# A change to a kernel

A Trainium2 kernel in raw Bass for eight cores. Each change is traced through the code before it is run; then its result is given, and at the end why.

## The inputs

From the reference program:

~~~python
kernel_name = 'mk_rec_standalone_d1_rec_r8_054f4d'
~~~

The reference program's inputs, by name, type and shape, before any split over the cores:

~~~text
r_sequence_ids: int32 [1024, 200]
r_retrieved_indices: int32 [1024, 50]
L0_rec_item_embeddings: float32 [12500, 512]
L0_rec_W_rec: float32 [512, 512]
L0_rec_b_rec: float32 [512]
L0_rec_gate_W: float32 [512, 1024]
L0_rec_gate_b: float32 [512]
L0_rec_proj_W: float32 [12500, 512]
L0_rec_proj_b: float32 [12500]
~~~

## The kernel

This version passes the check below.

~~~python
from contextlib import ExitStack
import concourse.bass as bass
from concourse import mybir
ACT = mybir.ActivationFunctionType
ALU = mybir.AluOpType
F32 = mybir.dt.float32
F32R = mybir.dt.float32r
BF16 = mybir.dt.bfloat16
I32 = mybir.dt.int32
U16 = mybir.dt.uint16
U8 = mybir.dt.uint8
FP8 = mybir.dt.float8e5
P = 128
CORES = 8
BATCH, SEQ, TOPK, ITEMS, HID = 1024, 200, 50, 12500, 512
ROWS = BATCH // CORES
KT = HID // P
HI = -(-(ITEMS + 1) // P)
TILE_HIST, TILE_RETR = SEQ // 2, TOPK // 2
TILE_IDS = TILE_HIST + TILE_RETR
LO_WORDS, HI_WORDS = P // 2, HI // 2
RETR_WEIGHT = 256
FP8_ONE, FP8_RETR_WEIGHT = 0x3C, 0x5C
NO_ITEM = 63 << 8
SIDE, DUP = 4, 4
GROUP_ROWS = 4 * [24] + [16, 8, 4, 4]
GROUP_FIRST = [sum(GROUP_ROWS[:g]) for g in range(len(GROUP_ROWS))]
GROUPS, G = len(GROUP_ROWS), max(GROUP_ROWS)
ONEHOTS = 4
ACT_GROUPS = 4
TABLE_ROWS = 8
TABLE_SPANS = [(g, r, min(r + TABLE_ROWS, GROUP_FIRST[g] + GROUP_ROWS[g]))
               for g in range(GROUPS) for r in range(GROUP_FIRST[g], GROUP_FIRST[g] + GROUP_ROWS[g], TABLE_ROWS)]
TABLES = len(TABLE_SPANS)
TABLE_SLOTS = 3
WARM_UP, BETWEEN, KEEP_BUSY = 31, {0: 4, 1: 4, 2: 4}, 5
NCOL = 512
NBLK = -(-ITEMS // NCOL)
LAST_COLS = ITEMS - (NBLK - 1) * NCOL
BIAS_P, BIAS_N = 125, 100
QUARTERS = 4
QUARTER = P // QUARTERS
BIAS_COLS = NBLK // QUARTERS * NCOL + LAST_COLS
E_UNITS = HI // 2
W_UNITS = NBLK * KT // 2
UNITS = E_UNITS + W_UNITS
RAW, EXTRA, PARTS = 16, 8, 4
TAIL = 2
COUNT_AT = 2
BIAS_STORE, BIAS_LOAD = 20, 36
GATE_AFTER = RAW - 1
EARLY_SPLITS, SPLIT_AT = 1, 1
STAGE = 3
STORES = [sum(i % STAGE == s for i in list(range(NBLK // 2)) + [NBLK // 2 - 1, NBLK // 2]) for s in range(STAGE)]
assert NBLK % QUARTERS == 1 and ROWS == P and TILE_IDS <= P and HI % 2 == 0 and BIAS_P * BIAS_N == ITEMS and TAIL < PARTS
assert SEQ < RETR_WEIGHT and TOPK < RETR_WEIGHT
assert 4 * EXTRA * 2 * HID <= 2 * G * ONEHOTS * 2 * (LO_WORDS + HI_WORDS)
EARLY = (2 * 2 * G * ONEHOTS * (LO_WORDS + HI_WORDS) + 2 * (LO_WORDS + SIDE * HI_WORDS + P + DUP * 2 * ROWS)
         + (2 * 4 + 5 * 2) * 2 * ROWS + 2 * HI * ROWS)
SPARE = EARLY - 4 * (EXTRA * 2 * HID + STAGE * 2 * NCOL + 2 * HID + 5 * KT * ROWS) - 2 * BIAS_COLS
def group_tables(g):
    return [i for i in range(TABLES) if TABLE_SPANS[i][0] == g]
def block_cols(n):
    return NCOL if n < NBLK - 1 else LAST_COLS
def raw_slot(u):
    if u < E_UNITS:
        return u % RAW
    w = (u - E_UNITS) % (RAW + EXTRA)
    return RAW + w if w < EXTRA else (E_UNITS + w - EXTRA) % RAW
def raw_before(u):
    return next((v for v in range(u - 1, -1, -1) if raw_slot(v) == raw_slot(u)), None)
def raw_loads(u):
    return sum(raw_slot(v) == raw_slot(u) for v in range(u + 1))
def load_order():
    order, w = [], E_UNITS
    for u in range(E_UNITS):
        order.append(u)
        if u == GATE_AFTER:
            order.append("gate")
        if u >= RAW + 4 and u % 4 == 0 and w < E_UNITS + EXTRA:
            order.append(w)
            w += 1
    return order + list(range(w, UNITS))
def build(nc, ids, emb, w_rec, b_rec, w_gate, b_gate, w_proj, b_proj, out):
    bias_dram = nc.dram_tensor("bias_dram", (3, ITEMS), BF16, kind="Internal").ap()
    with ExitStack() as ctx:
        def sb(name, shape, dt, stack=ctx):
            return stack.enter_context(nc.sbuf_tensor(name, shape, dt))
        def sem(name):
            return ctx.enter_context(nc.semaphore(name))
        raw = sb("raw", [P, RAW, 2 * HID], F32)
        high = sb("high", [P, PARTS, 2 * HID], F32R)
        low = sb("low", [P, PARTS, 2 * HID], F32R)
        weight = sb("weight", [P, PARTS, 2, 2, ROWS], F32R)
        ident = sb("ident", [P, P], F32)
        ones = sb("ones", [P, P], BF16)
        brec_sb = sb("brec_sb", [P, KT], F32)
        bgate_sb = sb("bgate_sb", [P, KT], F32)
        bias_sb = sb("bias_sb", [P, BIAS_N], F32)
        bias_part = sb("bias_part", [P, 3, BIAS_N], BF16)
        row_i = sb("row_i", [P, 1], I32)
        is_hist = sb("is_hist", [P, 1], F32)
        is_retr = sb("is_retr", [P, 1], F32)
        wrap = sb("wrap", [P, 1], F32)
        bad_hist = sb("bad_hist", [P, 1], F32)
        word_factor = sb("word_factor", [P, 1], F32)
        word_shift = sb("word_shift", [P, 1], F32)
        length = sb("length", [P, 1], F32)
        recip = sb("recip", [P, 1], F32)
        sigmoid_out = sb("sigmoid_out", [P, 1], F32)
        with ExitStack() as early:
            lo_word = sb("lo_word", [P, ONEHOTS, 2 * G, LO_WORDS], U16, early)
            hi_word = sb("hi_word", [P, ONEHOTS, 2 * G // SIDE, HI_WORDS, SIDE], U16, early)
            lo_ramp = sb("lo_ramp", [P, LO_WORDS], U16, early)
            hi_ramp = sb("hi_ramp", [P, HI_WORDS, SIDE], U16, early)
            column = sb("column", [P, P], U16, early)
            lo_runs = sb("lo_runs", [P, 2 * ROWS, DUP], U16, early)
            raw_ids = sb("raw_ids", [P, 2 * ROWS], I32, early)
            from_end = sb("from_end", [P, 2 * ROWS], F32, early)
            no_item = sb("no_item", [P, 2 * ROWS], BF16, early)
            mask = sb("mask", [P, 2, ROWS], BF16, early)
            item = sb("item", [P, 2 * ROWS], U16, early)
            lo_id = sb("lo_id", [P, 2 * ROWS], U16, early)
            hi_id = sb("hi_id", [P, 2 * ROWS], U16, early)
            counts = sb("counts", [P, HI, ROWS], U16, early)
        with ExitStack() as later:
            raw_extra = sb("raw_extra", [P, EXTRA, 2 * HID], F32, later)
            bias_row = sb("bias_row", [P, BIAS_COLS], BF16, later)
            stage = sb("stage", [P, STAGE, 2 * NCOL], F32, later)
            pooled = sb("pooled", [P, HID], F32, later)
            retr = sb("retr", [P, HID], F32, later)
            pooled_t = sb("pooled_t", [P, KT, ROWS], F32, later)
            retr_t = sb("retr_t", [P, KT, ROWS], F32, later)
            user = sb("user", [P, KT, ROWS], F32, later)
            gate = sb("gate", [P, KT, ROWS], F32, later)
            mix = sb("mix", [P, KT, ROWS], F32, later)
            sb("spare", [P, SPARE // 4], F32, later)
            wgate_sb = sb("wgate_sb", [P, 2 * KT, HID], F32, later)
            wrec_sb = sb("wrec_sb", [P, KT, HID], F32, later)
        mix_high, mix_low = (weight[:, slot, :, :, :].rearrange("p t w b -> p (t w) b") for slot in (0, 1))
        psum = ctx.enter_context(nc.psum_tensor("psum", [P, 8, 512], F32))
        hist_sum, retr_sum = psum[:, 0, :], psum[:, 1, :]
        table = psum[:, 2:8, :].rearrange("p (s c) (d n) -> p s (c d) n", s=TABLE_SLOTS, d=TABLE_ROWS // 2)
        valid_count = psum[:, 2, 0:1]
        pooled_turn = psum[:, 2:4, 0:2 * P].rearrange("p h (k b) -> p h k b", k=2)
        retr_turn = psum[:, 4, :].rearrange("p (k b) -> p k b", k=KT)
        user_sum = [psum[:, bank, 0:ROWS] for bank in (5, 6, 7, 0)]
        gate_sum = [psum[:, bank, 0:ROWS] for bank in (1, 2, 3, 4)]
        logits = [psum[:, bank, 0:NCOL] for bank in (5, 6, 7, 0, 1, 2, 3, 4)]
        def raw_of(u):
            s = raw_slot(u)
            return raw[:, s, :] if s < RAW else raw_extra[:, s - RAW, :]
        def width(u):
            return 2 * HID if u < E_UNITS else 2 * block_cols((u - E_UNITS) // 2)
        def cols_of(g):
            return slice(2 * GROUP_FIRST[g], 2 * (GROUP_FIRST[g] + GROUP_ROWS[g]))
        def sets_of(g):
            return 2 * GROUP_ROWS[g] // SIDE
        lo_bytes = lo_word.rearrange("p s c w -> p (s c w)").bitcast(FP8)\
            .rearrange("p (s c v) -> p s c v", s=ONEHOTS, v=P)
        hi_bytes = hi_word.rearrange("p s h j r -> p (s h j r)").bitcast(FP8)\
            .rearrange("p (s h j r c) -> p s h j r c", s=ONEHOTS, h=2 * G // SIDE, r=SIDE, c=2)
        count_bytes = counts.bitcast(U8).rearrange("p h (b c) -> p h c b", c=2)
        ids_loaded = sem("ids_loaded")
        small_loaded = sem("small_loaded")
        raw_loaded = [sem(f"raw_loaded{s}") for s in range(RAW + EXTRA)]
        weights_loaded = sem("weights_loaded")
        bias_stored = sem("bias_stored")
        bias_loaded = sem("bias_loaded")
        stored = [sem(f"stored{s}") for s in range(STAGE)]
        ramps_ready = sem("ramps_ready")
        dve_step = sem("dve_step")
        mask_ready = sem("mask_ready")
        lo_split = sem("lo_split")
        lo_spread = sem("lo_spread")
        hi_compared = sem("hi_compared")
        lo_compared = sem("lo_compared")
        late_hi_ready = sem("late_hi_ready")
        hi_ready = sem("hi_ready")
        lo_ready = sem("lo_ready")
        table_ready = sem("table_ready")
        table_taken = sem("table_taken")
        count_ready = sem("count_ready")
        length_ready = sem("length_ready")
        bias_ready = sem("bias_ready")
        high_ready = sem("high_ready")
        low_ready = sem("low_ready")
        hist_weight_ready = sem("hist_weight_ready")
        retr_weight_ready = sem("retr_weight_ready")
        early_weight_ready = sem("early_weight_ready")
        unit_used = sem("unit_used")
        hist_done = sem("hist_done")
        pooled_ready = sem("pooled_ready")
        pooled_turned = sem("pooled_turned")
        pooled_t_ready = sem("pooled_t_ready")
        retr_ready = sem("retr_ready")
        retr_turned = sem("retr_turned")
        retr_t_ready = sem("retr_t_ready")
        user_done = sem("user_done")
        user_ready = sem("user_ready")
        gate_done = sem("gate_done")
        gate_ready = sem("gate_ready")
        mix_ready = sem("mix_ready")
        block_taken = sem("block_taken")
        block = ctx.enter_context(nc.Block())
        @block.sync
        def _(sp):
            def load_unit(u):
                before = raw_before(u)
                if before is not None:
                    sp.wait_ge(low_ready, before + 1)
                elif raw_slot(u) >= RAW:
                    sp.wait_ge(unit_used, 1)
                src = emb[u] if u < E_UNITS else w_proj[u - E_UNITS]
                sp.dma_start(raw_of(u)[:, 0:width(u)], src[:, 0:width(u)]).then_inc(raw_loaded[raw_slot(u)], 16)
            sp.dma_start(raw_ids[:, :], ids).then_inc(ids_loaded, 16)
            for step in load_order():
                if step == "gate":
                    sp.dma_start(wgate_sb[:, :, :], w_gate).then_inc(weights_loaded, 16)
                    sp.dma_start(wrec_sb[:, :, :], w_rec).then_inc(weights_loaded, 16)
                else:
                    load_unit(step)
                    if step == RAW - 1:
                        sp.dma_start(brec_sb[:, :], b_rec).then_inc(small_loaded, 16)
                        sp.dma_start(bgate_sb[:, :], b_gate).then_inc(small_loaded, 16)
                        sp.dma_start(bias_sb[0:BIAS_P, :], b_proj).then_inc(small_loaded, 16)
        @block.gpsimd
        def _(pool):
            nc.gpsimd.iota(row_i[:, :], pattern=[[0, 1]], base=0, channel_multiplier=1).then_inc(ramps_ready, 1)
            nc.gpsimd.memset(ones[:, :], 1.0).then_inc(ramps_ready, 1)
            nc.gpsimd.iota(hi_ramp[:, :, :], pattern=[[2 * P, HI_WORDS], [0, SIDE]], base=P,
                           channel_multiplier=0).then_inc(ramps_ready, 1)
            nc.gpsimd.iota(lo_ramp[:, :], pattern=[[2, LO_WORDS]], base=1, channel_multiplier=0)\
                .then_inc(ramps_ready, 1)
            nc.gpsimd.iota(column[:, :], pattern=[[1, P]], base=0, channel_multiplier=0).then_inc(ramps_ready, 1)
        @block.scalar
        def _(act):
            def spread_lo(cols):
                nc.scalar.activation(lo_runs[:, cols, :],
                                     lo_id[:, cols].unsqueeze(2).broadcast_to([P, cols.stop - cols.start, DUP]),
                                     ACT.Copy).then_inc(lo_spread, 1)
            def take_table(i):
                _, first, stop = TABLE_SPANS[i]
                act.wait_ge(table_ready, i + 1)
                nc.scalar.activation(
                    counts[:, :, first:stop],
                    table[:, i % TABLE_SLOTS, 0:stop - first, 0:HI].rearrange("p b h -> p h b"),
                    ACT.Copy).then_inc(table_taken, 1)
            def hi_onehots(g):
                act.wait_ge(hi_compared, g + 1)
                words = hi_word[:, g % ONEHOTS, 0:sets_of(g)]
                nc.scalar.activation(words, words, ACT.Relu, scale=word_factor[:, :], bias=word_shift[:, :])\
                    .then_inc(hi_ready, 1)
            def retr_weight(u):
                nc.scalar.activation(weight[:, u % PARTS, :, 1, :], count_bytes[:, 2 * u:2 * u + 2, 1, :],
                                     ACT.Copy).then_inc(retr_weight_ready, 1)
            def split_high(u):
                act.wait_ge(raw_loaded[raw_slot(u)], 16 * raw_loads(u))
                if u >= PARTS:
                    act.wait_ge(unit_used, u - PARTS + 1)
                nc.scalar.activation(high[:, u % PARTS, 0:width(u)], raw_of(u)[:, 0:width(u)],
                                     ACT.Copy).then_inc(high_ready, 1)
            def store_bias():
                act.wait_ge(bias_ready, 1)
                act.dma_start(bias_dram.rearrange("j (p n) -> p j n", p=BIAS_P),
                              bias_part[0:BIAS_P, :, :]).then_inc(bias_stored, 16)
            def load_bias():
                act.wait_ge(bias_stored, 16)
                whole = bias_dram[:, 0:(NBLK - 1) * NCOL].rearrange("j (n c) -> j n c", c=NCOL)
                for r in range(QUARTERS):
                    act.dma_start(bias_row[QUARTER * r:QUARTER * r + 3, 0:NBLK // QUARTERS * NCOL],
                                  whole[:, r::QUARTERS, :]).then_inc(bias_loaded, 16)
                act.dma_start(bias_row[0:3, NBLK // QUARTERS * NCOL:], bias_dram[:, (NBLK - 1) * NCOL:])\
                    .then_inc(bias_loaded, 16)
            def take_logits(n):
                s, half = n // 2 % STAGE, n % 2
                act.wait_ge(unit_used, E_UNITS + (n + 1) * KT // 2)
                if n // 2 >= STAGE and half == 0:
                    act.wait_ge(stored[s], 16 * (n // 2 // STAGE))
                nc.scalar.activation(stage[:, s, half * NCOL:half * NCOL + block_cols(n)], logits[n % 8][:, 0:block_cols(n)],
                                     ACT.Copy).then_inc(block_taken, 1)
            def store(first, blocks):
                s = first // 2 % STAGE
                act.wait_ge(block_taken, first + blocks)
                half, cols = first % 2, sum(block_cols(n) for n in range(first, first + blocks))
                act.dma_start(out[:, first * NCOL:first * NCOL + cols],
                              stage[:, s, half * NCOL:half * NCOL + cols]).then_inc(stored[s], 16)
            act.wait_ge(ramps_ready, 2)
            nc.scalar.activation(sigmoid_out[:, :], ones[:, 0:1], ACT.Sigmoid)
            act.wait_ge(lo_split, 1)
            spread_lo(cols_of(0))
            spread_lo(slice(cols_of(0).stop, 2 * ROWS))
            for g in range(GROUPS):
                if g < ACT_GROUPS:
                    hi_onehots(g)
                if g > 0:
                    for i in group_tables(g - 1):
                        take_table(i)
                if g == SPLIT_AT:
                    for u in range(EARLY_SPLITS):
                        split_high(u)
            for i in group_tables(GROUPS - 1):
                take_table(i)
            act.wait_ge(table_taken, TABLES)
            for u in range(E_UNITS):
                if u >= EARLY_SPLITS:
                    split_high(u)
                    retr_weight(u)
                if u == BIAS_STORE:
                    store_bias()
                if u == BIAS_LOAD:
                    load_bias()
            split_high(E_UNITS)
            split_high(E_UNITS + 1)
            for half in range(2):
                act.wait_ge(pooled_turned, half + 1)
                nc.scalar.activation(pooled_t[:, 2 * half:2 * half + 2, :], pooled_turn[:, half, :, :],
                                     ACT.Copy).then_inc(pooled_t_ready, 1)
            act.wait_ge(unit_used, E_UNITS)
            nc.scalar.activation(retr[:, :], retr_sum, ACT.Copy, scale=1.0 / TOPK).then_inc(retr_ready, 1)
            act.wait_ge(small_loaded, 48)
            for o in range(KT):
                act.wait_ge(user_done, o + 1)
                nc.scalar.activation(user[:, o, :], user_sum[o], ACT.Identity,
                                     bias=brec_sb[:, o:o + 1]).then_inc(user_ready, 1)
                if o == 1:
                    act.wait_ge(retr_turned, 1)
                    nc.scalar.activation(retr_t[:, :, :], retr_turn, ACT.Copy).then_inc(retr_t_ready, 1)
            split_high(E_UNITS + 2)
            split_high(E_UNITS + 3)
            for o in range(KT):
                act.wait_ge(gate_done, o + 1)
                nc.scalar.activation(gate[:, o, :], gate_sum[o], ACT.Sigmoid,
                                     bias=bgate_sb[:, o:o + 1]).then_inc(gate_ready, 1)
            for n in range(NBLK):
                for w in (2 * n + PARTS, 2 * n + PARTS + 1):
                    if w < W_UNITS:
                        split_high(E_UNITS + w)
                    if w == 2 * n + PARTS and n >= 2 and n % 2 == 0 and n < NBLK - 1:
                        store(n - 2, 2)
                take_logits(n)
                if n >= NBLK - 3:
                    store(n, 1)
            for s in range(STAGE):
                act.wait_ge(stored[s], 16 * STORES[s])
        @block.vector
        def _(dve):
            steps = [0]
            def then(ins):
                steps[0] += 1
                ins.then_inc(dve_step, 1)
                dve.wait_ge(dve_step, steps[0])
            def find_items():
                dve.wait_ge(ids_loaded, 16)
                nc.vector.tensor_scalar(from_end[:, :], raw_ids[:, :], 0.0, wrap[:, :], ALU.is_lt, ALU.mult)\
                    .then_inc(dve_step, 1)
                nc.vector.tensor_scalar(no_item[:, :], raw_ids[:, :], 0.0, bad_hist[:, :], ALU.is_equal, ALU.mult)
                steps[0] += 1
                dve.wait_ge(dve_step, steps[0])
                then(nc.vector.scalar_tensor_tensor(raw_ids[:, :], raw_ids[:, :], is_retr[:, :], from_end[:, :],
                                                    ALU.add, ALU.add))
                then(nc.vector.scalar_tensor_tensor(item[:, :], raw_ids[:, :], float(ITEMS), no_item[:, :],
                                                    ALU.min, ALU.max))
            def split_items():
                nc.vector.tensor_scalar(lo_id[:, :], item[:, :], P - 1, None, ALU.bitwise_and).then_inc(lo_split, 1)
                then(nc.vector.tensor_scalar(hi_id[:, :], item[:, :], -P & 0x3FFF, None, ALU.bitwise_and))
            def count_ids():
                nc.vector.tensor_scalar(mask[:, :, :].rearrange("p t (s r) -> p s t r", r=SIDE),
                                        raw_ids[:, :].rearrange("p (s t r) -> p s t r", t=2, r=SIDE),
                                        0.0, None, ALU.not_equal).then_inc(mask_ready, 1)
            def compare_hi(g):
                if g >= ONEHOTS:
                    dve.wait_ge(table_ready, group_tables(g - ONEHOTS)[-1] + 1)
                shape = [P, sets_of(g), HI_WORDS, SIDE]
                ids = hi_id[:, cols_of(g)].rearrange("p (s r) -> p s r", r=SIDE)
                nc.vector.tensor_tensor(hi_word[:, g % ONEHOTS, 0:sets_of(g)],
                                        hi_ramp[:, :, :].unsqueeze(1).broadcast_to(shape),
                                        ids.unsqueeze(2).broadcast_to(shape), ALU.bitwise_xor)\
                    .then_inc(hi_compared, 1)
            def compare_lo(g):
                dve.wait_ge(lo_spread, 1 if g == 0 else 2)
                cols = cols_of(g)
                shape = [P, cols.stop - cols.start, LO_WORDS // DUP, DUP]
                nc.vector.tensor_tensor(
                    lo_word[:, g % ONEHOTS, 0:cols.stop - cols.start, :].rearrange("p c (a b) -> p c a b", b=DUP),
                    lo_ramp[:, :].rearrange("p (a b) -> p a b", b=DUP).unsqueeze(1).broadcast_to(shape),
                    lo_runs[:, cols, :].unsqueeze(2).broadcast_to(shape), ALU.bitwise_xor).then_inc(lo_compared, 1)
            def hi_onehots(g):
                dve.wait_ge(hi_compared, g + 1)
                words = hi_word[:, g % ONEHOTS, 0:sets_of(g)]
                nc.vector.tensor_scalar(words, words, word_factor[:, :], word_shift[:, :], ALU.mult, ALU.add)\
                    .then_inc(late_hi_ready, 1)
            def lo_onehots(g):
                dve.wait_ge(lo_compared, g + 1)
                words = lo_word[:, g % ONEHOTS, 0:2 * GROUP_ROWS[g], :]
                nc.vector.tensor_scalar(words, words, float(-255 * FP8_ONE), float(FP8_ONE << 8), ALU.mult, ALU.add)\
                    .then_inc(lo_ready, 1)
            def hist_weight(u):
                if u >= PARTS:
                    dve.wait_ge(high_ready, u + 1)
                nc.vector.tensor_copy(weight[:, u % PARTS, :, 0, :], count_bytes[:, 2 * u:2 * u + 2, 0, :])\
                    .then_inc(hist_weight_ready, 1)
            def split_low(u):
                dve.wait_ge(high_ready, u + 1)
                nc.vector.tensor_tensor(low[:, u % PARTS, 0:width(u)], raw_of(u)[:, 0:width(u)],
                                        high[:, u % PARTS, 0:width(u)].bitcast(F32), ALU.subtract)\
                    .then_inc(low_ready, 1)
            def split_bias():
                dve.wait_ge(small_loaded, 48)
                whole, parts = bias_sb[0:BIAS_P, :], bias_part[0:BIAS_P, :, :]
                then(nc.vector.tensor_copy(parts[:, 0, :], whole))
                then(nc.vector.tensor_tensor(whole, whole, parts[:, 0, :], ALU.subtract))
                then(nc.vector.tensor_copy(parts[:, 1, :], whole))
                then(nc.vector.tensor_tensor(whole, whole, parts[:, 1, :], ALU.subtract))
                nc.vector.tensor_copy(parts[:, 2, :], whole).then_inc(bias_ready, 1)
            dve.wait_ge(ramps_ready, 1)
            then(nc.vector.tensor_scalar(is_hist[:, :], row_i[:, :], float(TILE_HIST), None, ALU.is_lt))
            then(nc.vector.tensor_scalar(wrap[:, :], is_hist[:, :], float(-ITEMS), float(ITEMS), ALU.mult, ALU.add))
            nc.vector.tensor_scalar(is_retr[:, :], is_hist[:, :], -1.0, 1.0, ALU.mult, ALU.add)
            nc.vector.tensor_scalar(bad_hist[:, :], is_hist[:, :], float(NO_ITEM), None, ALU.mult)
            then(nc.vector.tensor_scalar(word_shift[:, :], is_hist[:, :], float((FP8_ONE - FP8_RETR_WEIGHT) << 8),
                                         float(FP8_RETR_WEIGHT << 8), ALU.mult, ALU.add))
            then(nc.vector.tensor_scalar(word_factor[:, :], word_shift[:, :], -255 / 256 / P, None, ALU.mult))
            find_items()
            split_items()
            dve.wait_ge(ramps_ready, 4)
            compare_hi(0)
            for g in range(GROUPS):
                compare_lo(g)
                if g >= ACT_GROUPS:
                    hi_onehots(g)
                if g + 1 < GROUPS:
                    compare_hi(g + 1)
                lo_onehots(g)
            for u in range(EARLY_SPLITS):
                split_low(u)
            dve.wait_ge(table_taken, TABLES)
            for u in range(E_UNITS):
                hist_weight(u)
                if u < EARLY_SPLITS:
                    nc.vector.tensor_copy(weight[:, u % PARTS, :, 1, :], count_bytes[:, 2 * u:2 * u + 2, 1, :])\
                        .then_inc(early_weight_ready, 1)
                else:
                    split_low(u)
                if u == COUNT_AT:
                    count_ids()
                    dve.wait_ge(ramps_ready, 5)
                    nc.vector.tensor_tensor(ident[:, :], column[:, :], row_i[:, :].broadcast_to([P, P]),
                                            ALU.is_equal)
                if u == COUNT_AT + 4:
                    dve.wait_ge(count_ready, 1)
                    then(nc.vector.tensor_scalar(length[:, :], valid_count, 1.0, None, ALU.max))
                    nc.vector.reciprocal(recip[:, :], length[:, :]).then_inc(length_ready, 1)
                if u == BIAS_STORE - 4:
                    split_bias()
            split_low(E_UNITS)
            split_low(E_UNITS + 1)
            dve.wait_ge(hist_done, 1)
            dve.wait_ge(length_ready, 1)
            for half in range(2):
                cols = slice(half * HID // 2, (half + 1) * HID // 2)
                nc.vector.tensor_scalar(pooled[:, cols], hist_sum[:, cols], recip[:, :], None, ALU.mult)\
                    .then_inc(pooled_ready, 1)
            dve.wait_ge(retr_t_ready, 1)
            for o in range(KT):
                dve.wait_ge(user_ready, o + 1)
                nc.vector.tensor_tensor(mix[:, o, :], user[:, o, :], retr_t[:, o, :], ALU.subtract)\
                    .then_inc(dve_step, 1)
            steps[0] += KT
            split_low(E_UNITS + 2)
            split_low(E_UNITS + 3)
            dve.wait_ge(dve_step, steps[0])
            for o in range(KT):
                dve.wait_ge(gate_ready, o + 1)
                then(nc.vector.tensor_tensor(mix[:, o, :], mix[:, o, :], gate[:, o, :], ALU.mult))
                then(nc.vector.tensor_tensor(mix[:, o, :], mix[:, o, :], retr_t[:, o, :], ALU.add))
                then(nc.vector.tensor_copy(mix_high[:, o, :], mix[:, o, :]))
                nc.vector.tensor_tensor(mix_low[:, o, :], mix[:, o, :], mix_high[:, o, :].bitcast(F32),
                                        ALU.subtract).then_inc(mix_ready, 1)
            for u in range(E_UNITS + PARTS, UNITS):
                split_low(u)
        @block.tensor
        def _(pe):
            def make_tables(g):
                pe.wait_ge(lo_ready, g + 1)
                if g < ACT_GROUPS:
                    pe.wait_ge(hi_ready, g + 1)
                else:
                    pe.wait_ge(late_hi_ready, g - ACT_GROUPS + 1)
                for i in group_tables(g):
                    if i >= TABLE_SLOTS:
                        pe.wait_ge(table_taken, i - TABLE_SLOTS + 1)
                    for row in range(*TABLE_SPANS[i][1:]):
                        b, j = row - GROUP_FIRST[g], row - TABLE_SPANS[i][1]
                        for t in range(2):
                            half, r = 2 * (b // SIDE) + t, b % SIDE
                            last = nc.tensor.matmul(table[:, i % TABLE_SLOTS, j, 0:HI],
                                                    lo_bytes[0:TILE_IDS, g % ONEHOTS, half * SIDE + r, :],
                                                    hi_bytes[0:TILE_IDS, g % ONEHOTS, half, :, r, :],
                                                    start=t == 0, stop=t == 1)
                    last.then_inc(table_ready, 1)
            def sum_unit(u, which):
                if which == 1:
                    if u < EARLY_SPLITS:
                        pe.wait_ge(early_weight_ready, u + 1)
                    else:
                        pe.wait_ge(retr_weight_ready, u - EARLY_SPLITS + 1)
                to = (hist_sum, retr_sum)[which]
                for t in range(2):
                    tile = 2 * u + t
                    for part in (high, low):
                        last = nc.tensor.matmul(
                            to, weight[:, u % PARTS, t, which, :],
                            part[:, u % PARTS, t * HID:(t + 1) * HID],
                            start=tile == 0 and part is high, stop=tile == HI - 1 and part is low)
                return last
            def add_bias(first):
                for n in range(first, min(first + QUARTERS, NBLK)):
                    if n >= len(logits):
                        pe.wait_ge(block_taken, n - len(logits) + 1)
                    rows = slice(QUARTER * (n % QUARTERS), QUARTER * (n % QUARTERS) + 3)
                    col = n // QUARTERS * NCOL
                    nc.tensor.matmul(logits[n % 8][:, 0:block_cols(n)], ones[rows, :],
                                     bias_row[rows, col:col + block_cols(n)], start=True, stop=False)
            def keep_busy(times):
                for _ in range(times):
                    nc.tensor.matmul(hist_sum.rearrange("p (a b) -> p a b", b=P), ones[:, :],
                                     ones[:, :].unsqueeze(1).broadcast_to([P, HID // P, P]), start=True, stop=True)
            pe.wait_ge(ramps_ready, 2)
            keep_busy(WARM_UP)
            for g in range(GROUPS):
                make_tables(g)
                keep_busy(BETWEEN.get(g, 0))
            keep_busy(KEEP_BUSY)
            pe.wait_ge(table_taken, TABLES)
            for u in range(E_UNITS - TAIL):
                pe.wait_ge(low_ready, u + 1)
                pe.wait_ge(hist_weight_ready, u + 1)
                sum_unit(u, 0)
                sum_unit(u, 1).then_inc(unit_used, 1)
                if u == COUNT_AT + 2:
                    pe.wait_ge(mask_ready, 1)
                    nc.tensor.matmul(valid_count, mask[0:TILE_HIST, 0, :], ones[0:TILE_HIST, 0:1], start=True, stop=False)
                    nc.tensor.matmul(valid_count, mask[0:TILE_HIST, 1, :], ones[0:TILE_HIST, 0:1], start=False, stop=True)\
                        .then_inc(count_ready, 1)
            for u in range(E_UNITS - TAIL, E_UNITS):
                pe.wait_ge(low_ready, u + 1)
                pe.wait_ge(hist_weight_ready, u + 1)
                last = sum_unit(u, 0)
            last.then_inc(hist_done, 1)
            for u in range(E_UNITS - TAIL, E_UNITS - 1):
                sum_unit(u, 1).then_inc(unit_used, 1)
            for k in range(KT):
                pe.wait_ge(pooled_ready, k // 2 + 1)
                last = nc.tensor.transpose(pooled_turn[:, k // 2, k % 2, :], pooled[:, k * P:(k + 1) * P], ident[:, :])
                if k % 2 == 1:
                    last.then_inc(pooled_turned, 1)
            sum_unit(E_UNITS - 1, 1).then_inc(unit_used, 1)
            pe.wait_ge(weights_loaded, 32)
            pe.wait_ge(pooled_t_ready, 2)
            for o in range(KT):
                for k in range(KT):
                    last = nc.tensor.matmul(user_sum[o], wrec_sb[:, k, o * P:(o + 1) * P], pooled_t[:, k, :],
                                            start=k == 0, stop=k == KT - 1)
                last.then_inc(user_done, 1)
                if o == 0:
                    pe.wait_ge(retr_ready, 1)
                    for k in range(KT):
                        last = nc.tensor.transpose(retr_turn[:, k, :], retr[:, k * P:(k + 1) * P], ident[:, :])
                    last.then_inc(retr_turned, 1)
            pe.wait_ge(retr_t_ready, 1)
            for o in range(KT):
                for k in range(KT):
                    nc.tensor.matmul(gate_sum[o], wgate_sb[:, KT + k, o * P:(o + 1) * P], retr_t[:, k, :],
                                     start=k == 0, stop=False)
            for o in range(KT):
                for k in range(KT):
                    if o == 0:
                        pe.wait_ge(user_ready, k + 1)
                    last = nc.tensor.matmul(gate_sum[o], wgate_sb[:, k, o * P:(o + 1) * P], user[:, k, :],
                                            start=False, stop=k == KT - 1)
                last.then_inc(gate_done, 1)
            pe.wait_ge(bias_loaded, 16 * (QUARTERS + 1))
            add_bias(0)
            for n in range(NBLK):
                if n % QUARTERS == QUARTERS // 2:
                    add_bias(n + QUARTERS // 2)
                cols, to = block_cols(n), logits[n % 8][:, 0:block_cols(n)]
                for k in range(KT):
                    u, t = E_UNITS + (n * KT + k) // 2, k % 2
                    if n == 0:
                        pe.wait_ge(mix_ready, k + 1)
                    pe.wait_ge(low_ready, u + 1)
                    w_high, w_low = (part[:, u % PARTS, t * cols:(t + 1) * cols] for part in (high, low))
                    nc.tensor.matmul(to, mix_high[:, k, :], w_high, start=False, stop=False)
                    nc.tensor.matmul(to, mix_high[:, k, :], w_low, start=False, stop=False)
                    last = nc.tensor.matmul(to, mix_low[:, k, :], w_high, start=False, stop=k == KT - 1)
                    if t == 1:
                        last.then_inc(unit_used, 1)
def kernel(**inputs):
    import numpy as np
    import concourse.bacc as bacc
    from concourse.bass_utils import run_bass_kernel_spmd
    x = {k: np.asarray(v) for k, v in inputs.items()}
    seq, retr = x["r_sequence_ids"], x["r_retrieved_indices"]
    ids = np.zeros((2, P, BATCH), seq.dtype)
    ids[:, :TILE_HIST] = seq.T.reshape(2, TILE_HIST, BATCH)
    ids[:, TILE_HIST:TILE_IDS] = retr.T.reshape(2, TILE_RETR, BATCH)
    ids = ids.reshape(2, P, CORES, ROWS // SIDE, SIDE).transpose(2, 1, 3, 0, 4).reshape(CORES, P, 2 * ROWS)
    emb = x["L0_rec_item_embeddings"]
    emb_p = np.zeros((HI * P, HID), emb.dtype)
    emb_p[0] = emb[0]
    emb_p[1:1 + ITEMS] = emb
    emb_p = np.ascontiguousarray(emb_p.reshape(E_UNITS, 2, P, HID).transpose(0, 2, 1, 3)).reshape(E_UNITS, P, 2 * HID)
    w_rec = np.ascontiguousarray(x["L0_rec_W_rec"].T.reshape(KT, P, HID).transpose(1, 0, 2))
    w_gate = np.ascontiguousarray(x["L0_rec_gate_W"].T.reshape(2 * KT, P, HID).transpose(1, 0, 2))
    w_t = x["L0_rec_proj_W"].T.reshape(2, 2, P, ITEMS).transpose(0, 2, 1, 3)
    w_proj = np.zeros((W_UNITS, P, 2 * NCOL), w_t.dtype)
    for n in range(NBLK):
        cols = block_cols(n)
        w_proj[2 * n:2 * n + 2, :, :2 * cols] = w_t[..., n * NCOL:n * NCOL + cols].reshape(2, P, 2 * cols)
    shared = {
        "emb": emb_p, "w_rec": w_rec,
        "b_rec": np.ascontiguousarray(x["L0_rec_b_rec"].reshape(KT, P).T), "w_gate": w_gate,
        "b_gate": np.ascontiguousarray(x["L0_rec_gate_b"].reshape(KT, P).T), "w_proj": w_proj,
        "b_proj": np.ascontiguousarray(x["L0_rec_proj_b"].reshape(BIAS_P, BIAS_N)),
    }
    arrays = [{"ids": np.ascontiguousarray(ids[c]), **shared} for c in range(CORES)]
    nc = bacc.Bacc("TRN2", target_bir_lowering=False, num_devices=CORES)
    args = [nc.dram_tensor(n, a.shape, mybir.dt.from_np(a.dtype), kind="ExternalInput").ap()
            for n, a in arrays[0].items()]
    out = nc.dram_tensor("logits", (ROWS, ITEMS), F32, kind="ExternalOutput").ap()
    build(nc, *args, out)
    r = run_bass_kernel_spmd(nc, arrays, core_ids=list(range(CORES)))
    return np.concatenate([r.results[c]["logits"] for c in range(CORES)], axis=0)
~~~

## The check

Each version is built for the chip and then run in the instruction-level simulator with its race detector on. The run must end, and the outputs must be finite and agree with the reference within bounds. A version can fail by a data race, a semaphore race, a deadlock, NaN or inf, wrong values, a read of memory that it has not written, or a refusal by the build. The simulator fills memory that was never written with NaN and refuses most reads of bytes that still belong to an earlier tile. The race detector takes semaphore waits and drains, with what follows from them, as order. Queue order serves between TensorE's matmuls and transposes, except in the row-tile case below; on another engine it does not order a compute instruction's write after an earlier compute instruction's read, whatever the distance. It also counts as data races, when nothing orders them, two engines on one PSUM bank and 32-partition quadrant, reads included; two matmuls from different row tiles of one tiling mode into one bank and quadrant; and two Pool instructions in which different Q7 cores both read or both write the same 16 partitions, the cores being counted from each operand's start partition. A wait on an engine's compute instruction covers its earlier compute instructions. Most reads of SBUF or PSUM bytes last written under another tensor's name are refused, padding included.

## Change 1, to the kernel above

~~~diff
--- before.py
+++ after.py
@@ -37,22 +37,23 @@
 NCOL = 512
 NBLK = -(-ITEMS // NCOL)
 LAST_COLS = ITEMS - (NBLK - 1) * NCOL
-BIAS_P, BIAS_N = 125, 100
 QUARTERS = 4
 QUARTER = P // QUARTERS
 BIAS_COLS = NBLK // QUARTERS * NCOL + LAST_COLS
+BIAS_ROWS = QUARTER * (QUARTERS - 1) + 3
 E_UNITS = HI // 2
 W_UNITS = NBLK * KT // 2
 UNITS = E_UNITS + W_UNITS
 RAW, EXTRA, PARTS = 16, 8, 4
 TAIL = 2
 COUNT_AT = 2
-BIAS_STORE, BIAS_LOAD = 20, 36
+BIAS_LOAD, BIAS_SPLIT, BIAS_PIECE = 24, 28, 1024
+BIAS_STEPS = 5 * (NBLK // QUARTERS * NCOL // BIAS_PIECE + 1)
 GATE_AFTER = RAW - 1
 EARLY_SPLITS, SPLIT_AT = 1, 1
 STAGE = 3
 STORES = [sum(i % STAGE == s for i in list(range(NBLK // 2)) + [NBLK // 2 - 1, NBLK // 2]) for s in range(STAGE)]
-assert NBLK % QUARTERS == 1 and ROWS == P and TILE_IDS <= P and HI % 2 == 0 and BIAS_P * BIAS_N == ITEMS and TAIL < PARTS
+assert NBLK % QUARTERS == 1 and ROWS == P and TILE_IDS <= P and HI % 2 == 0 and TAIL < PARTS
 assert SEQ < RETR_WEIGHT and TOPK < RETR_WEIGHT
 assert 4 * EXTRA * 2 * HID <= 2 * G * ONEHOTS * 2 * (LO_WORDS + HI_WORDS)
 EARLY = (2 * 2 * G * ONEHOTS * (LO_WORDS + HI_WORDS) + 2 * (LO_WORDS + SIDE * HI_WORDS + P + DUP * 2 * ROWS)
@@ -82,7 +83,6 @@
             w += 1
     return order + list(range(w, UNITS))
 def build(nc, ids, emb, w_rec, b_rec, w_gate, b_gate, w_proj, b_proj, out):
-    bias_dram = nc.dram_tensor("bias_dram", (3, ITEMS), BF16, kind="Internal").ap()
     with ExitStack() as ctx:
         def sb(name, shape, dt, stack=ctx):
             return stack.enter_context(nc.sbuf_tensor(name, shape, dt))
@@ -96,8 +96,8 @@
         ones = sb("ones", [P, P], BF16)
         brec_sb = sb("brec_sb", [P, KT], F32)
         bgate_sb = sb("bgate_sb", [P, KT], F32)
-        bias_sb = sb("bias_sb", [P, BIAS_N], F32)
-        bias_part = sb("bias_part", [P, 3, BIAS_N], BF16)
+        row_j = sb("row_j", [P, 1], I32)
+        beyond = sb("beyond", [P, 2], F32)
         row_i = sb("row_i", [P, 1], I32)
         is_hist = sb("is_hist", [P, 1], F32)
         is_retr = sb("is_retr", [P, 1], F32)
@@ -138,6 +138,7 @@
             wgate_sb = sb("wgate_sb", [P, 2 * KT, HID], F32, later)
             wrec_sb = sb("wrec_sb", [P, KT, HID], F32, later)
         mix_high, mix_low = (weight[:, slot, :, :, :].rearrange("p t w b -> p (t w) b") for slot in (0, 1))
+        whole_bias, last_bias = stage.rearrange("p s c -> p (s c)"), pooled[:, 0:LAST_COLS]
         psum = ctx.enter_context(nc.psum_tensor("psum", [P, 8, 512], F32))
         hist_sum, retr_sum = psum[:, 0, :], psum[:, 1, :]
         table = psum[:, 2:8, :].rearrange("p (s c) (d n) -> p s (c d) n", s=TABLE_SLOTS, d=TABLE_ROWS // 2)
@@ -165,7 +166,7 @@
         small_loaded = sem("small_loaded")
         raw_loaded = [sem(f"raw_loaded{s}") for s in range(RAW + EXTRA)]
         weights_loaded = sem("weights_loaded")
-        bias_stored = sem("bias_stored")
+        bias_cleared = sem("bias_cleared")
         bias_loaded = sem("bias_loaded")
         stored = [sem(f"stored{s}") for s in range(STAGE)]
         ramps_ready = sem("ramps_ready")
@@ -213,6 +214,15 @@
                     sp.wait_ge(unit_used, 1)
                 src = emb[u] if u < E_UNITS else w_proj[u - E_UNITS]
                 sp.dma_start(raw_of(u)[:, 0:width(u)], src[:, 0:width(u)]).then_inc(raw_loaded[raw_slot(u)], 16)
+            def load_bias():
+                sp.wait_ge(bias_cleared, 2)
+                blocks = b_proj[0:(NBLK - 1) * NCOL].rearrange("(n c) -> n c", c=NCOL)
+                for r in range(QUARTERS):
+                    of = blocks[r::QUARTERS, :].unsqueeze(0)
+                    sp.dma_start(whole_bias[QUARTER * r:QUARTER * r + 3, :].rearrange("p (n c) -> p n c", c=NCOL),
+                                 of.broadcast_to([3, NBLK // QUARTERS, NCOL])).then_inc(bias_loaded, 16)
+                sp.dma_start(last_bias[0:3, :],
+                             b_proj[(NBLK - 1) * NCOL:].unsqueeze(0).broadcast_to([3, LAST_COLS])).then_inc(bias_loaded, 16)
             sp.dma_start(raw_ids[:, :], ids).then_inc(ids_loaded, 16)
             for step in load_order():
                 if step == "gate":
@@ -220,10 +230,11 @@
                     sp.dma_start(wrec_sb[:, :, :], w_rec).then_inc(weights_loaded, 16)
                 else:
                     load_unit(step)
+                    if step == BIAS_LOAD:
+                        load_bias()
                     if step == RAW - 1:
                         sp.dma_start(brec_sb[:, :], b_rec).then_inc(small_loaded, 16)
                         sp.dma_start(bgate_sb[:, :], b_gate).then_inc(small_loaded, 16)
-                        sp.dma_start(bias_sb[0:BIAS_P, :], b_proj).then_inc(small_loaded, 16)
         @block.gpsimd
         def _(pool):
             nc.gpsimd.iota(row_i[:, :], pattern=[[0, 1]], base=0, channel_multiplier=1).then_inc(ramps_ready, 1)
@@ -233,6 +244,9 @@
             nc.gpsimd.iota(lo_ramp[:, :], pattern=[[2, LO_WORDS]], base=1, channel_multiplier=0)\
                 .then_inc(ramps_ready, 1)
             nc.gpsimd.iota(column[:, :], pattern=[[1, P]], base=0, channel_multiplier=0).then_inc(ramps_ready, 1)
+            pool.wait_ge(unit_used, 1)
+            nc.gpsimd.memset(whole_bias, 0.0).then_inc(bias_cleared, 1)
+            nc.gpsimd.memset(last_bias, 0.0).then_inc(bias_cleared, 1)
         @block.scalar
         def _(act):
             def spread_lo(cols):
@@ -260,18 +274,6 @@
                     act.wait_ge(unit_used, u - PARTS + 1)
                 nc.scalar.activation(high[:, u % PARTS, 0:width(u)], raw_of(u)[:, 0:width(u)],
                                      ACT.Copy).then_inc(high_ready, 1)
-            def store_bias():
-                act.wait_ge(bias_ready, 1)
-                act.dma_start(bias_dram.rearrange("j (p n) -> p j n", p=BIAS_P),
-                              bias_part[0:BIAS_P, :, :]).then_inc(bias_stored, 16)
-            def load_bias():
-                act.wait_ge(bias_stored, 16)
-                whole = bias_dram[:, 0:(NBLK - 1) * NCOL].rearrange("j (n c) -> j n c", c=NCOL)
-                for r in range(QUARTERS):
-                    act.dma_start(bias_row[QUARTER * r:QUARTER * r + 3, 0:NBLK // QUARTERS * NCOL],
-                                  whole[:, r::QUARTERS, :]).then_inc(bias_loaded, 16)
-                act.dma_start(bias_row[0:3, NBLK // QUARTERS * NCOL:], bias_dram[:, (NBLK - 1) * NCOL:])\
-                    .then_inc(bias_loaded, 16)
             def take_logits(n):
                 s, half = n // 2 % STAGE, n % 2
                 act.wait_ge(unit_used, E_UNITS + (n + 1) * KT // 2)
@@ -306,10 +308,6 @@
                 if u >= EARLY_SPLITS:
                     split_high(u)
                     retr_weight(u)
-                if u == BIAS_STORE:
-                    store_bias()
-                if u == BIAS_LOAD:
-                    load_bias()
             split_high(E_UNITS)
             split_high(E_UNITS + 1)
             for half in range(2):
@@ -318,7 +316,7 @@
                                      ACT.Copy).then_inc(pooled_t_ready, 1)
             act.wait_ge(unit_used, E_UNITS)
             nc.scalar.activation(retr[:, :], retr_sum, ACT.Copy, scale=1.0 / TOPK).then_inc(retr_ready, 1)
-            act.wait_ge(small_loaded, 48)
+            act.wait_ge(small_loaded, 32)
             for o in range(KT):
                 act.wait_ge(user_done, o + 1)
                 nc.scalar.activation(user[:, o, :], user_sum[o], ACT.Identity,
@@ -405,14 +403,22 @@
                 nc.vector.tensor_tensor(low[:, u % PARTS, 0:width(u)], raw_of(u)[:, 0:width(u)],
                                         high[:, u % PARTS, 0:width(u)].bitcast(F32), ALU.subtract)\
                     .then_inc(low_ready, 1)
-            def split_bias():
-                dve.wait_ge(small_loaded, 48)
-                whole, parts = bias_sb[0:BIAS_P, :], bias_part[0:BIAS_P, :, :]
-                then(nc.vector.tensor_copy(parts[:, 0, :], whole))
-                then(nc.vector.tensor_tensor(whole, whole, parts[:, 0, :], ALU.subtract))
-                then(nc.vector.tensor_copy(parts[:, 1, :], whole))
-                then(nc.vector.tensor_tensor(whole, whole, parts[:, 1, :], ALU.subtract))
-                nc.vector.tensor_copy(parts[:, 2, :], whole).then_inc(bias_ready, 1)
+            def split_bias(step):
+                first = step // 5 * BIAS_PIECE
+                if first < (NBLK - 1) // QUARTERS * NCOL:
+                    whole = whole_bias[0:BIAS_ROWS, first:first + BIAS_PIECE]
+                else:
+                    whole = last_bias[0:3, :]
+                part = bias_row[0:whole.shape[0], first:first + whole.shape[1]]
+                if step == 0:
+                    dve.wait_ge(bias_loaded, 16 * (QUARTERS + 1))
+                if step % 5 in (0, 2):
+                    then(nc.vector.tensor_copy(part, whole))
+                elif step % 5 in (1, 3):
+                    then(nc.vector.scalar_tensor_tensor(whole, part, beyond[0:whole.shape[0], step % 5 // 2:step % 5 // 2 + 1],
+                                                        whole, ALU.mult, ALU.add))
+                else:
+                    nc.vector.tensor_copy(part, whole).then_inc(bias_ready, 1)
             dve.wait_ge(ramps_ready, 1)
             then(nc.vector.tensor_scalar(is_hist[:, :], row_i[:, :], float(TILE_HIST), None, ALU.is_lt))
             then(nc.vector.tensor_scalar(wrap[:, :], is_hist[:, :], float(-ITEMS), float(ITEMS), ALU.mult, ALU.add))
@@ -451,8 +457,13 @@
                     dve.wait_ge(count_ready, 1)
                     then(nc.vector.tensor_scalar(length[:, :], valid_count, 1.0, None, ALU.max))
                     nc.vector.reciprocal(recip[:, :], length[:, :]).then_inc(length_ready, 1)
-                if u == BIAS_STORE - 4:
-                    split_bias()
+                if u == COUNT_AT + 1:
+                    then(nc.vector.tensor_scalar(row_j[:, :], row_i[:, :], QUARTER - 1, None, ALU.bitwise_and))
+                    for part in range(2):
+                        then(nc.vector.tensor_scalar(beyond[:, part:part + 1], row_j[:, :], float(part + 1), -1.0,
+                                                     ALU.is_ge, ALU.mult))
+                if 0 <= u - BIAS_SPLIT < BIAS_STEPS:
+                    split_bias(u - BIAS_SPLIT)
             split_low(E_UNITS)
             split_low(E_UNITS + 1)
             dve.wait_ge(hist_done, 1)
@@ -515,7 +526,7 @@
                             start=tile == 0 and part is high, stop=tile == HI - 1 and part is low)
                 return last
             def add_bias(first):
-                for n in range(first, min(first + QUARTERS, NBLK)):
+                for n in range(first, first + QUARTERS + (first + QUARTERS == NBLK - 1)):
                     if n >= len(logits):
                         pe.wait_ge(block_taken, n - len(logits) + 1)
                     rows = slice(QUARTER * (n % QUARTERS), QUARTER * (n % QUARTERS) + 3)
@@ -580,10 +591,10 @@
                     last = nc.tensor.matmul(gate_sum[o], wgate_sb[:, k, o * P:(o + 1) * P], user[:, k, :],
                                             start=False, stop=k == KT - 1)
                 last.then_inc(gate_done, 1)
-            pe.wait_ge(bias_loaded, 16 * (QUARTERS + 1))
+            pe.wait_ge(bias_ready, BIAS_STEPS // 5)
             add_bias(0)
             for n in range(NBLK):
-                if n % QUARTERS == QUARTERS // 2:
+                if n % QUARTERS == QUARTERS // 2 and n + QUARTERS < NBLK:
                     add_bias(n + QUARTERS // 2)
                 cols, to = block_cols(n), logits[n % 8][:, 0:block_cols(n)]
                 for k in range(KT):
@@ -623,7 +634,7 @@
         "emb": emb_p, "w_rec": w_rec,
         "b_rec": np.ascontiguousarray(x["L0_rec_b_rec"].reshape(KT, P).T), "w_gate": w_gate,
         "b_gate": np.ascontiguousarray(x["L0_rec_gate_b"].reshape(KT, P).T), "w_proj": w_proj,
-        "b_proj": np.ascontiguousarray(x["L0_rec_proj_b"].reshape(BIAS_P, BIAS_N)),
+        "b_proj": np.ascontiguousarray(x["L0_rec_proj_b"]),
     }
     arrays = [{"ids": np.ascontiguousarray(ids[c]), **shared} for c in range(CORES)]
     nc = bacc.Bacc("TRN2", target_bir_lowering=False, num_devices=CORES)
~~~

### Trace

1. The hunks, in the diff's order.
   - Constants: BIAS_P and BIAS_N go. BIAS_ROWS = 99, BIAS_LOAD = 24, BIAS_SPLIT = 28, BIAS_PIECE = 1024, BIAS_STEPS = 20.
   - Buffers: `bias_dram`, `bias_sb` and `bias_part` go. `row_j` and `beyond` come. `whole_bias` is a view of `stage`, and `last_bias` a view of `pooled`.
   - Semaphores: `bias_stored` becomes `bias_cleared`.
   - SP: `load_bias` after unit 24, five DMAs on `bias_loaded`; one small load fewer.
   - Pool: a wait for `unit_used` 1, then memsets of both views.
   - ACT: the bias store and load go; the `small_loaded` wait is 32.
   - DVE: a `split_bias` in 20 steps, with `row_j` and `beyond` built at u = 3.
   - PE: the range and call condition of `add_bias` change, and the wait becomes `bias_ready` 4.
   - Host: `b_proj` is flat.

2. Sizes. NBLK = 25, LAST_COLS = 212, HI = 98, E_UNITS = 49. `stage` has 3·1024 = 3072 fp32 columns, exactly 6·512, so each quarter's load fits. The pieces start at 0, 1024, 2048 and 3072. `(NBLK - 1) // QUARTERS * NCOL` = 3072, so step 15 selects `last_bias`, and `bias_row` columns 3072 to 3283 match BIAS_COLS = 3284. Steps 0 to 19 run at u = 28 to 47, below 49. `bias_ready` rises at steps 4, 9, 14 and 19, which makes 4 = 20 // 5. The counts agree.

3. Arithmetic. `row_j` is the partition and 31. `beyond` is -1 where `row_j` ≥ 1 or ≥ 2, else 0 (or negative zero). Row 32r keeps the whole value and gives its bf16 rounding. Row 32r+1 subtracts one rounding, and row 32r+2 subtracts two. These are the three parts that the ones matmul adds. Every dependent step goes through `then`, which waits. Step 4 has no wait, but the next piece touches other columns. Each operand starts at partition 0, so the quadrant rule is met.

4. PE order. At n = 2, 6, 10, 14 and 18, `add_bias` gets 4, 8, 12, 16 and 20. For first = 20 the added term is true, giving blocks 20 to 24. At n = 22 the guard 26 < 25 is false. Block 24 needs `block_taken` 17, met by ACT's block 16, whose products PE issued before n = 18. No cycle arises there.

5. Could SP's new wait make a cycle? SP waits for `bias_cleared` 2 after unit 24. Pool waits only for `unit_used` 1, which needs unit 0 and its weights. Units 0 to 24 are loaded by then, and DVE first needs the bias at u = 28. The semaphore totals are 2 for `bias_cleared`, 80 for `bias_loaded` and 32 for `small_loaded`. No deadlock.

6. Which bytes lie under the memsets? `early` and `later` are successive stacks over one region, as the EARLY and SPARE sums show. Counting from its start:
   - early: `lo_word` 24576 and `hi_word` 18816 bytes end at 43392. `lo_ramp` ends at 43520, `hi_ramp` at 43912, `column` at 44168, `lo_runs` at 46216, `raw_ids` at 47240, `from_end` at 48264, `no_item` at 48776, `mask` at 49288, `item` at 49800, `lo_id` at 50312, `hi_id` at 50824. `counts` ends at 75912, equal to EARLY.
   - later: `raw_extra` ends at 32768, `bias_row` at 39336, `stage` at 51624, `pooled` at 53672.
   The first memset therefore covers `column`, `raw_ids`, `mask` and the first 800 bytes of `counts`. The second covers the next 848 bytes of `counts`, to byte 1648.

7. Is everything under the first memset finished at `unit_used` 1? That increment sits on `sum_unit(0, 1)`. Before it PE waited `low_ready` 1, `hist_weight_ready` 1 and `early_weight_ready` 1, plus `table_taken`. Those cover the one-hot groups and unit 0's count reads, so the onehots, ramps and id words before the tables are closed.
   DVE's u = 1 `hist_weight` reads `count_bytes[:, 2:4, 0, :]`, bytes 512 to 1023 of `counts`, of which 512 to 799 lie in `stage`. It signals `hist_weight_ready` 2, for which Pool does not wait. ACT's `retr_weight(1)` reads the same rows and is equally unwaited.

8. Do later readers fall under it too? At u = 2 `count_ids` reads `raw_ids` and writes `mask`, then the `ident` comparison reads `column`. PE reads `mask` at u = 4, after `mask_ready`. Nothing in DVE's path from u = 1 to u = 2 is implied by `unit_used` 1, and Pool's memsets signal only `bias_cleared`, which SP alone awaits. Neither direction is ordered. The overview in the Trainium skill says engines run in parallel and are ordered only through semaphores. Small alignment padding could not move `raw_ids` or `mask` out of a 12288-byte `stage`.

9. The second memset: `counts` bytes 800 to 1647 are rows 3 to 6, read for units 1, 2 and 3 by DVE and ACT. Pool's earlier memset takes time but is no order against them. Same fault, second place.

10. Later accesses of these views. The `bias_loaded` DMAs follow `bias_cleared`. DVE's write of `pooled` follows the split's own waited steps; step 19 reads `last_bias`, and `split_low` follows without `then`. PE's unit work does not cover step 19 by itself. The DVE write of `pooled` waits `hist_done`, which needs `low_ready` 49, signalled by an instruction after step 19, and a wait on an instruction covers earlier ones, so it closes. ACT's first `stage` write follows `unit_used` from products issued after `bias_ready` 4, which also closes. `bias_row` lies under `hi_word`, finished by `table_taken`.

11. Ranking. The memset of `stage` against DVE's and ACT's reads of `counts`, `raw_ids` and `column`, and against the `mask` write, is unordered on every schedule. Should the memset land between the mask write and PE's read, a refused stale read would also occur, but that depends on timing, and the conflict with the unit 1 readers comes earlier. The forecast is a data race between Pool's clearing and the early tensors still in use.

Verdict before the run: it fails with a data race (chance of passing: 4 in 100).

### Result

The version failed with a data race.

~~~text
RaceCondition: Single-core race (core 0)
WRITE(stage) without proper synchronization with prior op READ(counts) which is DVE instruction #44, but this WRITE is only synchronized with DVE instructions through #43.
Prior Instruction I-844 : DVE TensorCopy out=[dt.float32r@weight_set+512:[[2048, 128], [256, 2], [1, 128]]] in=[dt.uint8@counts_set+512:[[25088, 128], [2, 256]]]  update:S[hist_weight_ready]++1
Current Instruction I-253 :  PL Memset wait:S[unit_used]>=1 out=[dt.float32@stage_set:[[3072, 128], [1, 3072]]] mode=Const constant=0  update:S[bias_cleared]++1
~~~

## Trying a fix

Step 7 found this. DVE #44, I-844, is `hist_weight(1)`, reading `counts` from byte 512; the Memset I-253 waits only for `S[unit_used]>=1`, reaching #43. Steps 7, 8 and 9 name other exposed accesses. A wait for `count_ready` 1, signalled after PE's last `mask` read, covers all.

~~~diff
--- before.py
+++ after.py
@@ -245,5 +245,5 @@
                 .then_inc(ramps_ready, 1)
             nc.gpsimd.iota(column[:, :], pattern=[[1, P]], base=0, channel_multiplier=0).then_inc(ramps_ready, 1)
-            pool.wait_ge(unit_used, 1)
+            pool.wait_ge(count_ready, 1)
             nc.gpsimd.memset(whole_bias, 0.0).then_inc(bias_cleared, 1)
             nc.gpsimd.memset(last_bias, 0.0).then_inc(bias_cleared, 1)
~~~

Before signalling `count_ready`, PE has waited for `hist_weight_ready` 5 and `retr_weight_ready` 4, covering the `counts` reads through unit 4, `count_ids` and the `column` read. The semaphore total stays 1. SP needs the clearing only after unit 24, so no cycle appears. The bias path was never reached in the run; the bitwise step on the int32 `row_j` and the split's values are the remaining risk, a modest one. Chance of passing: 86 in 100.

The patched version passed the check.

The run confirms that the wait for `count_ready` 1 is enough for both memsets, and that the bias path passes, its bitwise step on `row_j` included; the patched version was not run on a chip. It cures the fault. It gives up clearing during units 1 to 4. Waiting for `unit_used` 6 would also do, since PE raises it after the `mask` matmuls, one unit later.

## Why change 1 failed

The rule that decides is in the message: a write must be synchronised with the prior read. The Trainium skill's big-picture page adds that engines run in parallel and are ordered only through semaphores. In the first kernel `stage` was first written by `take_logits`, after `unit_used` 51, and `pooled` by DVE after `hist_done`.

On a chip, zeroes could replace counts, `raw_ids` or `mask` before they are used; not run.

The trace in hindsight. Step 7 decided it, on the layout added up in step 6: it names the very read that the message reports, and the missing wait. The result settles whether `unit_used` 1 reaches unit 1's reads: it does not. ACT's read in step 7, the `raw_ids`, `mask` and `column` conflicts of step 8 and the `last_bias` clearing of step 9 are not reported, though the code supports them. The patched version has none of them: its one later wait stands before both memsets.

To carry over. When a buffer that shares bytes with an earlier phase gets a new, earlier first write, add up both layouts in bytes. Then check that what the new write waits for follows, directly or through other waits, the last read and the last write of every old tensor under it, on each engine that touches it.
